# A change to a kernel

A Trainium2 kernel in raw Bass. Each change is traced through the code before it is run; then its result is given, and at the end why.

## The inputs

From the reference program:

~~~python
kernel_name = 'mk_macaron_d1_jaxref_r8_a5b7fc'
~~~

The reference program's inputs, by name, type and shape:

~~~text
L0_attn_x: float32 [1, 1024, 256]
L0_attn_Wq: float32 [256, 256]
L0_attn_Wk: float32 [256, 256]
L0_attn_Wv: float32 [256, 256]
L0_attn_Wo: float32 [256, 256]
L0_attn_norm_w: float32 [256]
L0_ffn_gate_w: float32 [16, 256]
L0_ffn_sgate_w: float32 [1, 256]
L0_ffn_w13: float32 [16, 352, 256]
L0_ffn_w2: float32 [16, 256, 176]
L0_ffn_shared_gate_up_w: float32 [1408, 256]
L0_ffn_shared_down_w: float32 [256, 704]
~~~

## The kernel

This version passes the check below. Parts that the changes do not touch are left out, as marked.

~~~python
import math
from contextlib import ExitStack
import numpy as np
import concourse.bass as bass
from concourse import mybir
F32 = mybir.dt.float32
F32R = mybir.dt.float32r
I32 = mybir.dt.int32
ALU = mybir.AluOpType
ACT = mybir.ActivationFunctionType
AX = mybir.AxisListType
P = 128
N = 1024
D = 256
KD = D // P
NT = N // P
HALF = 512
# ... lines 18 to 28 stand in the diff
NH = 2
LN_EPS, RMS_EPS = 1e-5, 1e-6
TL = (TOPK * N + NE * (P - 1)) // P
# ... lines 32 to 34 left out
RESULTS = TL * P + TOPK * N
NX, NY = 6, 4
# ... lines 37 to 43 stand in the diff
C_TILE = C_SLOT + TL
C_BASE = C_TILE + TL
# ... lines 46 to 53 left out
def macaron(nc, x, w13, w2a, w2b, wsh1, wsh2, wgate, wkqv, woT, normw, consts, out):
    ctx = ExitStack()
    def sb(name, shape, dt=F32):
        return ctx.enter_context(nc.sbuf_tensor(name, shape, dt))
    def sem(name):
        return ctx.enter_context(nc.semaphore(name))
    with ctx:
# ... lines 61 to 66 stand in the diff
        XR = sb("XR", [P, NT, ROW])
        XT = sb("XT", [P, KD, N])
        WH = sb("WH", [P, NE, KD, 2 * FE], F32R)
        with nc.sbuf_tensor("WL", [P, NE, KD, 2 * FE], F32R) as WL:
            pass
        WR_all = sb("WR", [P, NE * KD * 2 * FE])
        WR = WR_all.rearrange("p (e k n) -> p e k n", e=NE, k=KD)
# ... lines 74 to 84 left out
        with nc.sbuf_tensor("W2L", [P, NE, D], F32R) as W2L:
            pass
        W2R_all = sb("W2R", [P, NE * D])
        W2R = W2R_all.rearrange("p (e n) -> p e n", e=NE)
        with nc.sbuf_tensor("W2B", [P, NE, D], F32R) as W2B:
            pass
        W2Q = sb("W2Q", [P, NE, D])
        WS1 = sb("WS1", [P, KD, 2 * NJ - 1, P])
        WS2 = sb("WS2", [P, NJ, D])
        WG = sb("WG", [P, KD, NC])
        WA = aside(KD, 3 * D)
# ... lines 96 to 108 left out
        ex = sb("ex", [P, NT, NE])
# ... lines 110 to 115 left out
        gt = sb("gt", [P, NT, NE])
# ... lines 117 to 124 left out
        vf = sb("vf", [P, TL])
        tab = sb("tab", [P, TL], I32)
# ... lines 127 to 148 stand in the diff
        back_all = WR_all[:, 0:NT * TOPK * D]
        back = back_all.rearrange("p (a n) -> p a n", n=D)
        acb = [back_all[:, t * TOPK * D:(t + 1) * TOPK * D] for t in range(NT)]
        def result_of(t, k):
            return back[:, TOPK * t + k, :]
# ... lines 154 to 157 left out
        V = back[:, NT:2 * NT, :]
# ... lines 159 to 165 left out
        ST = [by_head(back[:, 3 * NT + p, :]) for p in range(3)]
        lf, ls, lm, G = (area(4 * HALF + i * NH * NT, NH * NT).rearrange("p (h t) -> p h t", h=NH) for i in range(4))
        SM = [aside(NH * P) for _ in range(3)]
# ... lines 169 to 172 left out
        ident = cst[:, C_ID:C_ID + P]
# ... lines 174 to 180 left out
        token_row = cst[:, C_TOK:C_TOK + NT]
        s_x = [sem(f"s_x{q}") for q in range(4)]
# ... lines 183 to 189 stand in the diff
        s_lg, s_lgc, s_ex, s_sgx, s_sel, s_rank, s_pos, s_disp, s_last, s_tab, s_chain = (
            sem(n) for n in "s_lg s_lgc s_ex s_sgx s_sel s_rank s_pos s_disp s_last s_tab s_chain".split())
        s_ug, s_uu, s_usi, s_uh, s_u2, s_xsh = (sem(n) for n in "s_ug s_uu s_usi s_uh s_u2 s_xsh".split())
        s_xs = [sem(f"s_xs{i}") for i in range(NX)]
        s_tx, s_xtc, s_l1, s_sil, s_hma, s_hm, s_ht, s_htc, s_hl, s_l2, s_y = (
# ... lines 195 to 201 stand in the diff
            sem("a_" + n) for n in "vp v kg qk c kt sc kv sm u st o ow".split())
        f_sq, f_y, f_ln, f_r = (sem("f_" + n) for n in "sq y ln r".split())
        block = ctx.enter_context(nc.Block())
        def wait(eng, s, v):
            if v > 0:
                eng.wait_ge(s, v)
        def half(h):
            return slice(h * HALF, (h + 1) * HALF)
        def tok(t):
            return slice(t * P, (t + 1) * P)
        def tiles_of(h):
            return slice(HT * h, HT * (h + 1))
        def quarter(q):
            return slice(q * D, (q + 1) * D)
# ... lines 216 to 222 stand in the diff
        def rates_to(c, t):
            return NT // 2 * c + (t // 2 + 1 if c < 2 else t + 1)
        def ups(f, u):
            return (NJ - 1) * (2 * f + u // NJ) + min(u % NJ + 1, NJ - 1)
        def shared_to(f, t):
# ... lines 228 to 239 stand in the diff
                sp.dma_start(X[:, 2 * q:2 * q + 2, :], x[:, 2 * q:2 * q + 2, :]).then_inc(s_x[q], 16)
            load_x(0)
            load_x(1)
            sp.dma_start(cst[:, :], consts).then_inc(s_cst, 16)
            sp.dma_start(WG[:, :, :], wgate).then_inc(s_wg, 16)
            load_x(2)
            load_x(3)
            sp.dma_start(WS1[:, :, 0:4, :], wsh1[:, :, 0:4, :]).then_inc(s_ws, 16)
            sp.dma_start(WS2[:, 0:2, :], wsh2[:, 0:2, :]).then_inc(s_ws, 16)
            sp.wait_ge(s_set, 1)
            sp.dma_start(slots_dram[NE * CAP:, :], zeros[:, :]).then_inc(s_fill, 16)
            sp.dma_start(WS1[:, :, 4:, :], wsh1[:, :, 4:, :]).then_inc(s_ws2, 16)
# ... lines 252 to 261 stand in the diff
            def tails(f):
                sp.wait_ge(s_last, f + 1)
# ... lines 264 to 275 stand in the diff
                sp.wait_ge(s_disp, 16 * NT * TOPK * (f + 1))
# ... lines 277 to 284 stand in the diff
                for i in range(TL - NY, TL):
                    sp.wait_ge(s_ys[i % NY], 16 * stored(f, i))
                for t in range(NT):
                    sp.dma_start(acb[t], by_token[:, t, :]).then_inc(s_acb[t], 16)
# ... lines 289 to 296 left out
        def _(pe):
            def keep_warm(n, bank):
                for _ in range(n):
                    pe.matmul(ps[:, bank, :], warm[:, 0:P], warm[:, :], start=True, stop=True)
            def turned(c, t):
                pe.wait_ge(s_xn, NT * c + t + 1)
                wait(pe, s_xc, NT * c + t - (1 if c < 2 else 0))
                for k in range(KD):
                    mm = pe.transpose(ps[:, t_bank(c, t), k * P:(k + 1) * P], XR[:, t, k * P:(k + 1) * P], ident)
                mm.then_inc(s_tp, 1)
            def logits(f, t):
                pe.wait_ge(s_xc, NT * 2 * f + t + 1)
                for k in range(KD):
                    mm = pe.matmul(ps[:, logits_bank(f, t // HT), t * NC:(t + 1) * NC], XT[:, k, tok(t)], WG[:, k, :], start=k == 0, stop=k == KD - 1)
                if t % HT == HT - 1:
                    mm.then_inc(s_lg, 1)
            def ranks(f, h):
                pe.wait_ge(s_sel, 2 * f + h + 1)
                if h == 1:
                    count = ps[:, 3, RK + NT * NE:RK + NT * NE + NE]
                    pe.matmul(count, ones[:, :], upto[0][:, :, HT - 1], start=True, stop=False)
                    pe.matmul(count, ones[:, :], upto[1][:, :, HT - 1], start=False, stop=True)
                to = ps[:, ranks_bank(f, h), RK + h * HT * NE:RK + (h + 1) * HT * NE]
                pe.matmul(to, ones[:, :], upto[h][:, :, :].rearrange("p e t -> p t e"), start=True, stop=False)
                if h == 1:
                    pe.matmul(to, ones[:, :], spread(upto[0][:, :, HT - 1], 1, HT), start=False, stop=False)
                pe.matmul(to, minus_later, gt[:, tiles_of(h), :].rearrange("p t e -> p (t e)"), start=False, stop=True).then_inc(s_rank, 1)
# ... lines 324 to 340 left out
            def unit_out(f, u):
                h, j = u // NJ, u % NJ
                if u == 0:
                    pe.wait_ge(s_xc, NT * (2 * f + 1))
                if u == NJ:
                    pe.wait_ge(s_last, f + 1)
                if u == FRONT[f]:
                    pe.wait_ge(s_y, TL * (f + 1))
                first, done = j == 0 or u == FRONT[f], j == NJ - 1 or u == FRONT[f] - 1
                pe.wait_ge(s_uh, UNITS * f + u + 1)
                rows = slice(0, LAST if j == NJ - 1 else P)
                for i in range(4):
                    mm = pe.matmul(ps[:, 2 * h + i // 2, i % 2 * D:(i % 2 + 1) * D], Hs[u % 2][rows, tok(i)], WS2[rows, j, :],
                                   start=first and i % 2 == 0, stop=done, skip_group_check=True)
                mm.then_inc(s_u2, 1)
            def slot_turn(f, i):
# ... lines 357 to 359 left out
                wait(pe, s_xtc, TL * f + i - 1)
                wait(pe, s_xl, TL * f + i - 1)
                for k in range(KD):
# ... lines 363 to 370 stand in the diff
                else:
                    pe.wait_ge(s_hm, TL * f + i - 1)
                to = ps[:, 4 + i % 2, 0:2 * FE]
                for k in range(KD):
                    token = xt[i % 2][:, k * P:(k + 1) * P]
# ... lines 376 to 378 left out
                for k in range(KD):
                    mm = pe.matmul(to, xl[i % 2][:, k * P:(k + 1) * P], WH[:, bass.ds(e, 1), k, :].rearrange("p a n -> p (a n)"),
                                   start=False, stop=k == KD - 1)
                mm.then_inc(s_l1, 1)
            def slot_hidden(f, i):
                pe.wait_ge(s_hm, TL * f + i + 1)
                wait(pe, s_hl, TL * f + i - 1)
                for c in range(2):
                    mm = pe.transpose(ps[:, 6 + i % 2, c * P:(c + 1) * P], hm[i % 2][:, c * P:(c + 1) * P], ident)
                mm.then_inc(s_ht, 1)
# ... lines 389 to 397 stand in the diff
                pe.wait_ge(s_htc, TL * f + i + 1)
                to = ps[:, 2 + i % 2, 0:D]
                hi, lo = ht[i % 2], hl[i % 2]
                w2h = W2H[:, bass.ds(e, 1), :].rearrange("p a n -> p (a n)")
                w2l = W2L[:, bass.ds(e, 1), :].rearrange("p a n -> p (a n)")
                pe.matmul(to, hi[:, 0:P], w2h, start=True, stop=False)
                pe.matmul(to, hi[:, 0:P], w2l, start=False, stop=False)
                pe.matmul(to, hi[:, P:2 * P], W2B[:, bass.ds(e, 1), :].rearrange("p a n -> p (a n)"), start=False, stop=False)
# ... lines 406 to 411 stand in the diff
            def ffn(f):
# ... lines 413 to 443 stand in the diff
                    unit_out(f, u - 1)
                unit_out(f, FRONT[f] - 1)
                keep_warm((6, 18)[f], 6)
# ... lines 447 to 461 left out
                unit_in(f, FRONT[f])
                for u in range(FRONT[f] + 1, UNITS):
# ... lines 464 to 469 stand in the diff
                        mm = pe.matmul(ps[:, bank + 2 * h + e, :], WA[:, k, cols + e * P:cols + (e + 1) * P], XT[:, k, half(h)],
                                       start=k == 0, stop=k == KD - 1)
                    mm.then_inc(done, 1)
                def keys_in(h):
# ... lines 474 to 476 left out
                    for e in range(NH):
# ... lines 478 to 483 stand in the diff
                for t in range(2, 4):
                    turned(1, t)
                keys_in(0)
                for e in range(NH):
                    turned(1, 4 + 2 * e)
# ... lines 489 to 493 left out
                for t in range(NT):
                    pe.wait_ge(a_sk, t // 2 + 1)
                    for k in range(KD):
                        mm = pe.matmul(ps[:, t // 2, t % 2 * D:(t % 2 + 1) * D], XT[:, k, tok(t)], WA[:, k, 2 * D:3 * D],
# ... lines 498 to 501 left out
                def turn_k(t):
                    pe.wait_ge(a_kg, t + 1)
                    wait(pe, a_kt, t)
                    for h in range(NH):
                        mm = pe.transpose(ps[:, B_KT, h * P:(h + 1) * P], Kg[t % 2][:, h, :], ident)
# ... lines 507 to 521 left out
                def outputs(t):
# ... lines 523 to 526 left out
                    for h in range(NH):
                        to = ps[:, t % 2, h * P:(h + 1) * P]
                        mm = pe.matmul(to, V[:, t, h * P:(h + 1) * P], SM[t % 3][:, h * P:(h + 1) * P], start=True, stop=t == 0)
                        if t > 0:
                            mm = pe.matmul(to, ST[t % 3][:, h, :], Qd[t % 4][:, h, :], start=False, stop=True)
                    mm.then_inc(a_o, 1)
                def product(t):
# ... lines 534 to 536 left out
                    wait(pe, s_xu, t)
# ... lines 538 to 540 left out
                    for k in range(NH):
# ... lines 542 to 548 stand in the diff
                    if i < NT:
                        scores(i)
                    if i == 0:
# ... lines 552 to 567 stand in the diff
            attention()
            ffn(1)
        @block.scalar
        def _(act):
            chain = [0]
            def rates(c, t, n):
                some = slice(t, t + n)
# ... lines 575 to 578 left out
            def copied(c, t):
                act.wait_ge(s_tp, NT * c + t + 1)
                src = ps[:, t_bank(c, t), 0:D].rearrange("p (k n) -> p k n", k=KD)
                act.activation(XT[:, :, tok(t)], src, ACT.Copy).then_inc(s_xc, 1)
            def norm(c):
                rates(c, 0, 2)
# ... lines 585 to 597 stand in the diff
                sgate = ps[:, logits_bank(f, h), 0:NT * NC].rearrange("p (t c) -> p t c", c=NC)[:, tiles_of(h), NE]
                act.activation(sgt[:, tiles_of(h)], sgate, ACT.Exp, scale=-1.0).then_inc(s_sgx, 1)
            def unit(f, u):
                act.wait_ge(s_ug, UNITS * f + u + 1)
                wait(act, s_uh, UNITS * f + u - 1)
                rows = slice(0, LAST if u % NJ == NJ - 1 else P)
                act.activation(Sg[u % 2][rows, :], ps[rows, 4 + u % 2, :], ACT.Silu).then_inc(s_usi, 1)
            def slots(f):
                def turned(i):
                    act.wait_ge(s_tx, TL * f + i + 1)
                    wait(act, s_l1, TL * f + i - 1)
                    act.activation(xt[i % 2], ps[:, i % 2, 0:D], ACT.Copy).then_inc(s_xtc, 1)
                def silu(i):
                    act.wait_ge(s_l1, TL * f + i + 1)
                    wait(act, s_hm, TL * f + i - 1)
                    act.activation(sg[i % 2], ps[:, 4 + i % 2, 0:FE], ACT.Silu).then_inc(s_sil, 1)
                def hidden(i):
                    act.wait_ge(s_ht, TL * f + i + 1)
                    wait(act, s_l2, TL * f + i - 1)
# ... lines 617 to 627 stand in the diff
                    if i + 1 < TL:
                        turned(i + 1)
                    if 1 <= i <= TL:
                        hidden(i - 1)
# ... lines 632 to 649 stand in the diff
                        act.wait_ge(s_we[e // 4], 16)
                    act.activation(WH[:, e, :, :], WR[:, e, :, :], ACT.Copy).then_inc(s_wh, 1)
# ... lines 652 to 660 stand in the diff
                        part2(u)
                slots(f)
                for u in range(FRONT[f], UNITS):
                    unit(f, u)
            def attention():
# ... lines 666 to 680 left out
                def decays(q):
                    act.wait_ge(a_A, q + 1)
                    a = A[:, :, quarter(q)]
                    some = slice(max(2 * q, 1), 2 * q + 2)
# ... lines 685 to 697 left out
                def outputs(t):
                    act.wait_ge(a_o, t + 1)
                    wait(act, f_y, t - 3)
                    out_t = ps[:, t % 2, 0:NH * P].rearrange("p (h n) -> p h n", h=NH)
                    act.activation(OT[t % 4][:, :, :], out_t, ACT.Copy).then_inc(a_ow, 1)
                def rms(t):
                    act.wait_ge(f_y, t + 1)
                    act.activation(rl[:, t:t + 1], ps[:, B_Y, D:D + 1], ACT.Ln, bias=eps_rms[:, :], scale=1.0 / D).then_inc(f_ln, 1)
# ... lines 706 to 712 stand in the diff
                    if 1 <= i < NT:
                        state(i)
                    if 1 <= i <= NT:
# ... lines 716 to 721 stand in the diff
                logs(1)
# ... lines 723 to 729 left out
                step(2)
# ... lines 731 to 738 stand in the diff
            act.preload_act_table_set("natural_log_exp_and_others")
# ... lines 740 to 742 left out
        def _(pool):
            def dispatch(f):
                for t in range(NT):
                    pool.wait_ge(s_pos, 2 * f + t // HT + 1)
                    for r in range(TOPK):
# ... lines 748 to 754 stand in the diff
                    pool.wait_ge(s_y, TL * f + i + 1)
                    pool.indirect_dma_start(
                        out=results_dram[:, :], out_offset=bass.IndirectOffsetOnAxis(ap=idx[:, i:i + 1], axis=0),
# ... lines 758 to 763 stand in the diff
                pool.wait_ge(a_steps, 4)
                pool.memset(steps[:, :].rearrange("p (c n) -> p c n", n=CH)[:, :, 0], 0.0).then_inc(a_steps, 1)
                def grown(t):
                    pool.wait_ge(a_e, t // 2 + 1)
                    pool.wait_ge(a_K, t // 4 + 1)
                    wait(pool, a_sc, t - 1)
# ... lines 770 to 774 left out
                def squares(t):
                    pool.wait_ge(a_ow, t + 1)
                    wait(pool, f_y, t - 1)
                    pool.tensor_tensor(Os[t % 2], OT[t % 4][:, :, :], OT[t % 4][:, :, :], ALU.mult).then_inc(f_sq, 1)
                for i in range(NT + 3):
# ... lines 780 to 782 left out
                    if i >= 3:
# ... lines 784 to 789 stand in the diff
            for at in (0, RB):
                pool.memset(W2Q[at + RB // 2:at + RB, :, :], 0.0).then_inc(s_w2z, 1)
# ... lines 792 to 799 left out
        def _(dve):
            chain = [0]
            def link(ins):
                chain[0] += 1
                ins.then_inc(s_chain, 1)
                dve.wait_ge(s_chain, chain[0])
            def experts(a):
                return spread(a, 2, NE)
            def stats(c, t):
# ... lines 809 to 816 left out
                link(dve.bn_stats(st6[:, t, :], X[:, t, :]))
                dve.bn_aggr(mv[:, t, :], st6[:, t, :]).then_inc(s_mv, 1)
            def scale(c, t):
# ... lines 820 to 834 stand in the diff
                    dve.wait_ge(s_uu, ups(f, u))
                wait(dve, s_u2, UNITS * f + u - 1)
                if u % NJ < NJ - 1:
                    ins = dve.tensor_tensor(Hs[u % 2], ps[:, 6 + u % 2, :], Sg[u % 2], ALU.mult)
# ... lines 839 to 865 stand in the diff
            def shared_sums(f, h, units):
                dve.wait_ge(s_u2, UNITS * f + units)
                for i in range(4):
                    shared_sum(4 * h + i)
            def softmax(f, h):
                some = tiles_of(h)
                dve.wait_ge(s_lg, 2 * f + h + 1)
                logit = ps[:, logits_bank(f, h), 0:NT * NC].rearrange("p (t c) -> p t c", c=NC)[:, some, 0:NE]
                link(dve.tensor_reduce(t1[:, some], logit, AX.X, ALU.max))
                dve.tensor_tensor(lg[:, some, :], logit, experts(t1[:, some]), ALU.subtract).then_inc(s_lgc, 1)
            def choose(f, h):
                some = tiles_of(h)
# ... lines 878 to 884 left out
                kth = experts(m8[:, some, TOPK - 1])
                dve.tensor_tensor(gt[:, some, :], pr[:, some, :], kth, ALU.is_gt)
                link(dve.tensor_tensor(eq, pr[:, some, :], kth, ALU.is_equal))
                dve.tensor_reduce(t1[:, some], gt[:, some, :], AX.X, ALU.add)
                link(dve.tensor_tensor_scan(ce.rearrange("p t e -> p (t e)"), scan_e,
# ... lines 890 to 900 stand in the diff
                dve.tensor_tensor(XR[:, some, R_ID:R_ID + NE], ce, experts(token_row[:, some]), ALU.add)
            def gates(f, h):
                some = tiles_of(h)
                dve.wait_ge(s_sgx, 2 * f + h + 1)
                link(dve.tensor_scalar(t2[:, some], sgt[:, some], 1.0, 2.0, ALU.add, ALU.mult))
                link(dve.reciprocal(gate[:, some], t2[:, some]))
            def places(f, h):
                some = tiles_of(h)
                dve.wait_ge(s_rank, 2 * f + h + 1)
                rank = ps[:, ranks_bank(f, h), RK + h * HT * NE:RK + (h + 1) * HT * NE].rearrange("p (t e) -> p t e", e=NE)
                link(dve.tensor_tensor(lg[:, some, :], rank, spread(base1, 1, HT), ALU.add))
                link(dve.tensor_tensor(ex[:, some, :], lg[:, some, :], gt[:, some, :], ALU.mult))
                for t in range(HT * h, HT * (h + 1)):
                    ins = dve.max(m8[:, t, :], ex[:, t, :])
                link(ins)
                dve.tensor_scalar(pos[:, some, :], m8[:, some, 0:TOPK], -1.0, None, ALU.add).then_inc(s_pos, 1)
            def counts(f):
                dve.wait_ge(s_rank, 2 * f + 2)
                count = ps[:, 3, RK + NT * NE:RK + NT * NE + NE]
                link(dve.tensor_scalar(ti[:, :], count, float(P - 1), None, ALU.add))
                dve.scalar_tensor_tensor(last_row[:, :], count, -1.0, base1, ALU.add, ALU.add).then_inc(s_last, 1)
                link(dve.tensor_scalar(ti[:, :], ti[:, :], 7, None, ALU.logical_shift_right))
                link(dve.tensor_copy(tf[:, :], ti[:, :]))
                dve.tensor_tensor_scan(cum[:, :], ones[:, 0:NE], tf[:, :], 0.0, ALU.mult, ALU.add)
                link(dve.tensor_scalar(tf[:, :], tf[:, :], float(-2 * NE), float(CAP // P * 2 * NE + 1), ALU.mult, ALU.add))
# ... lines 926 to 936 left out
            def slots(f):
# ... lines 938 to 951 left out
                def turned(i):
                    dve.wait_ge(s_htc, TL * f + i + 1)
                    wait(dve, s_l2, TL * f + i - 1)
                    dve.tensor_tensor(hl[i % 2], ps[:, 6 + i % 2, 0:2 * P], ht[i % 2].bitcast(F32), ALU.subtract).then_inc(s_hl, 1)
# ... lines 956 to 965 left out
                for i in range(TL + 1):
# ... lines 967 to 972 left out
                        twice(i)
# ... lines 974 to 1025 stand in the diff
                slots(f)
            def attention():
                for h in range(2):
                    dve.wait_ge(a_s2, 2 * h + 2)
                    dve.tensor_scalar(K[:, :, half(h)], E1[:, :, half(h)], -1.0, 1.0, ALU.mult, ALU.add).then_inc(a_K, 1)
# ... lines 1031 to 1059 left out
                def summed(t):
# ... lines 1061 to 1065 left out
                    else:
                        dve.wait_ge(a_u, t)
                        for h in range(NH):
                            ins = dve.scalar_tensor_tensor(U[t % 2][:, h, :], U[(t - 1) % 2][:, h, :], G[:, h, t:t + 1], kv[:, h, :],
                                                           ALU.mult, ALU.add)
                        ins.then_inc(a_u, 1)
                def added(t):
# ... lines 1073 to 1078 left out
                for i in range(NT + 4):
# ... lines 1080 to 1085 left out
                    if i < 2:
                        sums(i + 2)
# ... lines 1088 to 1113 stand in the diff
                behind(1, t)
def layout(inputs):
    a = {k: np.asarray(v) for k, v in inputs.items()}
    def tiles(w):
        return np.ascontiguousarray(w.reshape(-1, P, w.shape[1]).transpose(1, 0, 2))
    w13, w2 = a["L0_ffn_w13"], a["L0_ffn_w2"]
# ... lines 1120 to 1160 left out
~~~

## The check

Each version is built for the chip and then run in the instruction-level simulator with its race detector on. The run must end, and the outputs must be finite and agree with the reference within bounds. A version can fail by a data race, a semaphore race, a deadlock, NaN or inf, wrong values, a read of memory that it has not written, or a refusal by the build. The simulator fills memory that was never written with NaN and refuses most reads of bytes that still belong to an earlier tile. The race detector takes semaphore waits and drains, with what follows from them, as order. Queue order serves between TensorE's matmuls and transposes, except in the row-tile case below; on another engine it does not order a compute instruction's write after an earlier compute instruction's read, whatever the distance. It also counts as data races, when nothing orders them, two engines on one PSUM bank and 32-partition quadrant, reads included; two matmuls from different row tiles of one tiling mode into one bank and quadrant; and two Pool instructions in which different Q7 cores both read or both write the same 16 partitions, the cores being counted from each operand's start partition. A wait on an engine's compute instruction covers its earlier compute instructions. Most reads of SBUF or PSUM bytes last written under another tensor's name are refused, padding included.

## Change 1, to the kernel above

~~~diff
--- before.py
+++ after.py
@@ -18,11 +18,12 @@
 NE, TOPK = 16, 4
 FE, FS = 176, 704
 KE = FE // 2
-PARTED = {1: (0, 2), 2: (2, 6), 3: (6, 10), 4: (10, 14), 5: (14, NE)}
+PARTED = {1: (0, 4), 2: (4, 8), 3: (8, 12), 4: (12, NE)}
 FA, RB = P, P // 2
 FB = FE - FA
 W2_STEP = 4
-PARTED2 = {5: (0, 4), 6: (4, 12), 7: (12, NE)}
+PARTED2_FIRST = 5
+PARTED2 = {6: (0, 8), 7: (8, NE)}
 HM = FA + 2 * RB
 NC = NE + 1
 CH = 64
@@ -37,7 +38,9 @@
 NJ = 6
 LAST = FS - (NJ - 1) * P
 UNITS = 2 * NJ
-FRONT = (8, 10)
+FRONT = (8, 9)
+BEHIND = ({0: (8, 9), 2: (10,), 3: (11,)}, {0: (9, 10), 2: (11,)})
+PUT_BY = (8, 14, 20, 26, 32)
 HT = NT // 2
 SHARED = NT + NT // 2
 C_ID, C_TRI, C_LE, C_SE, C_ST, C_SLOT = 0, 128, 384, 512, 512 + HT * NE, 512 + 2 * HT * NE
@@ -61,6 +64,8 @@
         ps = ctx.enter_context(nc.psum_tensor("ps", [P, 8, HALF], F32))
         slots_dram = nc.dram_tensor("slots", [SLOTS, ROW], F32, kind="Internal").ap()
         results_dram = nc.dram_tensor("results", [RESULTS, D], F32, kind="Internal").ap()
+        wl_dram = nc.dram_tensor("wl", [P, NE, KD, 2 * FE], F32, kind="Internal").ap()
+        w2l_dram = nc.dram_tensor("w2l", [P, NE, D], F32, kind="Internal").ap()
         by_token = results_dram[TL * P:, :].rearrange("(p t k) n -> p t (k n)", t=NT, k=TOPK)
         cst = sb("cst", [P, C_ALL])
         X = sb("X", [P, NT, D])
@@ -127,22 +132,24 @@
         first_row = sb("first_row", [P, TL], I32)
         last_row = sb("last_row", [P, NE], I32)
         idx = sb("idx", [P, TL], I32)
+        AR_HM = 4 * HALF + 2 * FE
+        AR_YS = AR_HM + 2 * HM
         with nc.sbuf_tensor("xt", [P, 2, D], F32R) as xt_all:
             with nc.sbuf_tensor("xl", [P, 2, D], F32R) as xl_all:
                 with nc.sbuf_tensor("ht", [P, 2, D], F32R) as ht_all:
                     with nc.sbuf_tensor("hl", [P, 2, D], F32R) as hl_all:
-                        with nc.sbuf_tensor("w2t", [P, 2, D], F32R) as w2t_all:
-                            pass
-        xt, xl, ht, hl, w2t = ([a[:, h, :] for h in range(2)] for a in (xt_all, xl_all, ht_all, hl_all, w2t_all))
-        AR_HM = 4 * HALF + 2 * FE
-        AR_YS = AR_HM + 2 * HM
+                        with nc.sbuf_tensor("between", [P, AR_YS - 8 * D], F32):
+                            with nc.sbuf_tensor("w2t", [P, W2_STEP, D], F32R) as w2t:
+                                pass
+        xt, xl, ht, hl = ([a[:, h, :] for h in range(2)] for a in (xt_all, xl_all, ht_all, hl_all))
         ar = sb("ar", [P, AR_YS + NY * D])
         def area(at, n):
             return ar[:, at:at + n]
         Sg = [area(h * HALF, HALF) for h in range(2)]
         Hs = [area((2 + h) * HALF, HALF) for h in range(2)]
         sg = [area(4 * HALF + h * FE, FE) for h in range(2)]
-        eq, ce, by_e = (area(4 * HALF + 2 * FE - (3 - i) * HT * NE, HT * NE).rearrange("p (t e) -> p t e", e=NE) for i in range(3))
+        eq, ce = (area(4 * HALF + 2 * FE - (3 - i) * HT * NE, HT * NE).rearrange("p (t e) -> p t e", e=NE) for i in range(2))
+        by_e = area(4 * HALF + 2 * FE - HT * NE, HT * NE).rearrange("p (e t) -> p e t", t=HT)
         hm = [area(AR_HM + h * HM, HM) for h in range(2)]
         xs = [XR[:, i, :] for i in range(NX)]
         ys = [area(AR_YS + i * D, D) for i in range(NY)]
@@ -183,7 +190,7 @@
         s_cst, s_wg, s_ws, s_ws2, s_w2, s_wa, s_wo, s_fill, s_out = (
             sem(n) for n in "s_cst s_wg s_ws s_ws2 s_w2 s_wa s_wo s_fill s_out".split())
         s_we = [sem(f"s_we{q}") for q in range(NE // 4)]
-        s_wh, s_wl, s_xl = (sem(n) for n in "s_wh s_wl s_xl".split())
+        s_wh, s_wl, s_xl, s_keep, s_wlr = (sem(n) for n in "s_wh s_wl s_xl s_keep s_wlr".split())
         s_w2z, s_w2q, s_w2h, s_w2l, s_w2b, s_w2t, s_w2d = (sem(n) for n in "s_w2z s_w2q s_w2h s_w2l s_w2b s_w2t s_w2d".split())
         s_set = sem("s_set")
         s_mv, s_ln, s_rs, s_xn, s_tp, s_xc = (sem(n) for n in "s_mv s_ln s_rs s_xn s_tp s_xc".split())
@@ -195,7 +202,7 @@
             sem(n) for n in "s_tx s_xtc s_l1 s_sil s_hma s_hm s_ht s_htc s_hl s_l2 s_y".split())
         s_ys = [sem(f"s_ys{i}") for i in range(NY)]
         s_acb = [sem(f"s_acb{t}") for t in range(NT)]
-        s_xa, s_xb, s_xu = sem("s_xa"), sem("s_xb"), sem("s_xu")
+        s_xa, s_xb, s_cmb, s_xu = sem("s_xa"), sem("s_xb"), sem("s_cmb"), sem("s_xu")
         a_kp, a_qp, a_sk, a_s2, a_sq, a_q, a_wo = (sem("a_" + n) for n in "kp qp sk s2 sq q wo".split())
         a_steps, a_L, a_K, a_A, a_e = (sem("a_" + n) for n in "steps L K A e".split())
         a_vp, a_v, a_kg, a_qk, a_c, a_kt, a_sc, a_kv, a_sm, a_u, a_st, a_o, a_ow = (
@@ -216,7 +223,7 @@
         def t_bank(c, t):
             return (t % 2, 6 + t % 2, 3)[c]
         def logits_bank(f, h):
-            return 0 if f == 1 and h == 1 else 2
+            return 2 if h == 0 else (5, 0)[f]
         def ranks_bank(f, h):
             return 1 if f == 1 and h == 0 else 3
         B_KT, B_SC, B_KV, B_Y = 4, 5, 6, 7
@@ -228,12 +235,16 @@
             return SHARED * f + (t if t < NT // 2 else t + NT // 2) + 1
         def stored(f, i):
             return len(range(i % NY, TL, NY)) * f + i // NY + 1
+        def by_tensor(f, t):
+            return f == 1 and t >= NT // 2
         PAIRS = ((0, 1), (1,))
         LEFT = ((0, 2), (0, 1, 2))
         def paired(f, t, pair):
-            return len(PAIRS[0]) * NT * min(f, 1) + len(PAIRS[f]) * t + PAIRS[f].index(pair) + 1
+            return 2 * NT * f + len(PAIRS[f]) * t + PAIRS[f].index(pair) + 1
         def added_to(f, t):
-            return len(LEFT[0]) * NT * min(f, 1) + len(LEFT[f]) * (t + 1)
+            if f == 0:
+                return 2 * (t + 1)
+            return 2 * NT + 3 * min(t + 1, NT // 2) + max(t + 1 - NT // 2, 0)
         @block.sync
         def _(sp):
             def load_x(q):
@@ -252,10 +263,10 @@
             sp.dma_start(WS2[:, 2:, :], wsh2[:, 2:, :]).then_inc(s_ws2, 16)
             for e in range(0, NE, 4):
                 sp.dma_start(WR[:, e:e + 4, :, :], w13[e:e + 4].rearrange("e k p n -> p e k n")).then_inc(s_we[e // 4], 16)
+            sp.dma_start(W2R[:, :, :], w2a).then_inc(s_w2, 16)
             sp.wait_ge(s_w2z, 2)
             for at in (0, RB):
                 sp.dma_start(W2Q[at:at + FB, :, :], w2b).then_inc(s_w2q, 16)
-            sp.dma_start(W2R[:, :, :], w2a).then_inc(s_w2, 16)
             def row(of, i):
                 return nc.values_load(of[0:1, i:i + 1], engines=[mybir.EngineType.SP], min_val=0, max_val=NE * CAP,
                                       skip_runtime_bounds_check_because="a row of an expert's, held at the last ones")
@@ -264,12 +275,19 @@
                 for e in range(NE):
                     sp.dma_start(slots_dram[bass.ds(row(last_row, e), P), :], zeros[:, :]).then_inc(s_fill, 16)
             tails(0)
+            def put_by(n):
+                if n < NE // 4:
+                    sp.wait_ge(s_wl, 4 * n + 4)
+                    sp.dma_start(wl_dram[:, 4 * n:4 * n + 4, :, :], WL[:, 4 * n:4 * n + 4, :, :].bitcast(F32)).then_inc(s_keep, 16)
+                else:
+                    sp.wait_ge(s_w2l, NE // W2_STEP)
+                    sp.dma_start(w2l_dram, W2L[:, :, :].bitcast(F32)).then_inc(s_keep, 16)
             for f in range(2):
                 if f == 1:
                     sp.wait_ge(s_xu, NT)
                     for e in range(0, NE, 4):
-                        sp.dma_start(WR[:, e:e + 4, :, :], w13[e:e + 4].rearrange("e k p n -> p e k n")).then_inc(s_we[e // 4], 16)
-                    sp.dma_start(W2R[:, :, :], w2a).then_inc(s_w2, 16)
+                        sp.dma_start(WL[:, e:e + 4, :, :].bitcast(F32), wl_dram[:, e:e + 4, :, :]).then_inc(s_wlr, 16)
+                    sp.dma_start(W2L[:, :, :].bitcast(F32), w2l_dram).then_inc(s_wlr, 16)
                     tails(1)
                 sp.wait_ge(s_tab, f + 1)
                 sp.wait_ge(s_fill, 16 * (1 + NE * (f + 1)))
@@ -277,8 +295,11 @@
                 for i in range(TL):
                     wait(sp, s_hm, TL * f + i - NX + 1)
                     sp.dma_start(xs[i % NX], slots_dram[bass.ds(row(first_row, i), P), :]).then_inc(s_xs[i % NX], 16)
+                    if f == 0 and i in PUT_BY:
+                        put_by(PUT_BY.index(i))
                 sp.wait_ge(s_l1, TL * (f + 1))
                 if f == 0:
+                    sp.wait_ge(s_keep, 16 * len(PUT_BY))
                     sp.dma_start(WA[:, :, :], wkqv).then_inc(s_wa, 16)
                     sp.dma_start(WO[:, :, :], woT).then_inc(s_wo, 16)
                     sp.dma_start(nw[:, :], normw).then_inc(s_wo, 16)
@@ -363,8 +384,10 @@
                     mm = pe.transpose(ps[:, i % 2, k * P:(k + 1) * P], xs[i % NX][:, k * P:(k + 1) * P], ident)
                 mm.then_inc(s_tx, 1)
             def slot_in(f, i, e):
-                if i == 0:
-                    pe.wait_ge(s_wl, NE * (f + 1))
+                if i == 0 and f == 0:
+                    pe.wait_ge(s_wl, NE)
+                if i == 0 and f == 1:
+                    pe.wait_ge(s_wlr, 16 * len(PUT_BY))
                 pe.wait_ge(s_xtc, TL * f + i + 1)
                 if i < 2:
                     pe.wait_ge(s_uh, UNITS * f + FRONT[f])
@@ -389,9 +412,9 @@
             def slot_out(f, i, e):
                 if i == 0:
                     pe.wait_ge(s_w2h, NE // W2_STEP)
-                    pe.wait_ge(s_w2l, NE // W2_STEP * (f + 1))
+                    pe.wait_ge(s_w2l, NE // W2_STEP)
                     pe.wait_ge(s_w2b, NE // W2_STEP)
-                    pe.wait_ge(s_w2d, NE)
+                    pe.wait_ge(s_w2d, NE // W2_STEP)
                 if i < 2:
                     pe.wait_ge(s_xsh, SHARED * f + NT)
                 wait(pe, s_y, TL * f + i - 1)
@@ -406,6 +429,13 @@
                 pe.wait_ge(s_hl, TL * f + i + 1)
                 pe.matmul(to, lo[:, 0:P], w2h, start=False, stop=False)
                 pe.matmul(to, lo[:, P:2 * P], W2B[:, bass.ds(e, 1), :].rearrange("p a n -> p (a n)"), start=False, stop=True).then_inc(s_l2, 1)
+            def added_up(t):
+                pe.wait_ge(s_acb[t], 32)
+                if by_tensor(1, t - 2):
+                    pe.wait_ge(s_xb, added_to(1, t - 2))
+                for k in range(TOPK):
+                    mm = pe.matmul(ps[:, t % 2, 0:D], ident, result_of(t, k), start=k == 0, stop=k == TOPK - 1)
+                mm.then_inc(s_cmb, 1)
             def expert(i):
                 return nc.values_load(tab[0:1, i:i + 1], engines=[mybir.EngineType.PE], min_val=0, max_val=NE - 1,
                                       skip_runtime_bounds_check_because="a count of tiles, held at the last expert's number")
@@ -413,31 +443,25 @@
                 if f == 0:
                     pe.wait_ge(s_cst, 16)
                     pe.wait_ge(s_wg, 16)
-                    for t in range(HT + 1):
-                        if t < HT:
+                    for t in range(NT + 1):
+                        if t < NT:
                             turned(0, t)
                         if t > 0:
                             logits(0, t - 1)
+                    ranks(0, 0)
                     unit_in(0, 0)
-                    ranks(0, 0)
+                    pe.wait_ge(s_sgx, 2)
                     unit_in(0, 1)
-                    for t in range(HT, NT + 1):
-                        if t < NT:
-                            turned(0, t)
-                        if t > HT:
-                            logits(0, t - 1)
-                    unit_out(0, 0)
-                    unit_in(0, 2)
-                    ranks(0, 1)
+                    pe.wait_ge(s_pos, 1)
                 else:
-                    unit_in(1, 0)
-                    ranks(1, 0)
+                    pe.wait_ge(s_xu, NT)
                     unit_in(1, 1)
-                    ranks(1, 1)
+                ranks(f, 1)
+                if f == 1:
                     pe.wait_ge(s_sgx, 4)
                     pe.wait_ge(s_pos, 3)
-                    unit_out(1, 0)
-                    unit_in(1, 2)
+                unit_out(f, 0)
+                unit_in(f, 2)
                 unit_out(f, 1)
                 for u in range(3, FRONT[f]):
                     unit_in(f, u)
@@ -464,6 +488,9 @@
                     unit_in(f, u)
                     unit_out(f, u - 1)
                 unit_out(f, UNITS - 1)
+                for t in range(NT):
+                    if by_tensor(f, t):
+                        added_up(t)
             def attention():
                 def project(h, e, cols, bank, done):
                     for k in range(KD):
@@ -478,6 +505,7 @@
                         project(h, e, 0, 0, a_kp)
                 def query_in(h, e):
                     project(h, e, D, 4, a_qp)
+                keep_warm(10, 4)
                 for t in range(2):
                     turned(1, t)
                 keep_warm(8, 4)
@@ -542,7 +570,7 @@
                         mm = pe.matmul(ps[:, B_Y, D:D + 1], Os[t % 2][:, k, :], ones[:, 0:1], start=k == 0, stop=k == NH - 1)
                     mm.then_inc(f_y, 1)
                 for i in range(NT + 6):
-                    if i < NT:
+                    if i < NT - 1:
                         turn_k(i)
                     if 1 <= i < NT:
                         kv(i - 1)
@@ -552,16 +580,20 @@
                         keep_warm(6, B_Y)
                     if 1 <= i <= NT:
                         outputs(i - 1)
+                    if i >= 6:
+                        logits(1, i - 6)
                     if 2 <= i < NT + 2:
                         product(i - 2)
+                    if i == NT + 3:
+                        ranks(1, 0)
                     if i == 5:
                         pe.wait_ge(a_v, NT // 2)
                     if 5 <= i < NT + 5:
                         turned(2, i - 5)
-                    if i >= 6:
-                        logits(1, i - 6)
+                    if i == NT + 2:
+                        unit_in(1, 0)
                     if i >= NT + 1:
-                        keep_warm(3, B_KV)
+                        keep_warm(3, B_SC)
             pe.wait_ge(s_set, 1)
             keep_warm(6, 3)
             ffn(0)
@@ -585,13 +617,13 @@
                 for q in range(1, 4):
                     copied(c, 2 * q - 2)
                     copied(c, 2 * q - 1)
-                    if c == 0 and 2 * q == HT:
-                        router(0, 0)
                     rates(c, 2 * q, 2)
                 if c > 0:
                     act.preload_act_table(ACT.Sigmoid)
-                for t in range(NT - 2, NT):
-                    copied(c, t)
+                copied(c, NT - 2)
+                if c == 0:
+                    router(0, 0)
+                copied(c, NT - 1)
             def router(f, h):
                 act.wait_ge(s_lgc, 2 * f + h + 1)
                 act.activation(ex[:, tiles_of(h), :], lg[:, tiles_of(h), :], ACT.Exp).then_inc(s_ex, 1)
@@ -617,11 +649,12 @@
                     act.activation(ht[i % 2], ps[:, 6 + i % 2, 0:2 * P], ACT.Copy).then_inc(s_htc, 1)
                 def result(i):
                     act.wait_ge(s_l2, TL * f + i + 1)
+                    if f == 0 and i == 0:
+                        act.wait_ge(s_w2d, NE // W2_STEP)
                     if i >= NY:
                         act.wait_ge(s_ys[i % NY], 16 * stored(f, i - NY))
                     act.activation(ys[i % NY], ps[:, 2 + i % 2, 0:D], ACT.Copy).then_inc(s_y, 1)
                 turned(0)
-                act.wait_ge(s_w2d, NE)
                 for i in range(TL + 2):
                     if i < TL:
                         silu(i)
@@ -632,18 +665,16 @@
                     if i >= 2:
                         result(i - 2)
             def part2(u):
-                some = PARTED2.get(u, (0, 0))
-                for e in range(*some):
-                    if e == 0:
-                        act.wait_ge(s_w2q, 32)
-                    wait(act, s_w2d, e - 1)
-                    act.activation(w2t[e % 2][RB:P, :], W2Q[RB:P, e, :], ACT.Copy).then_inc(s_w2t, 1)
-                for e in range(*some, W2_STEP):
-                    act.activation(W2B[0:RB, e:e + W2_STEP, :], W2Q[0:RB, e:e + W2_STEP, :], ACT.Copy).then_inc(s_w2b, 1)
-                if u == FRONT[0] - 1:
+                if u == PARTED2_FIRST:
                     act.wait_ge(s_w2, 16)
                     for e in range(0, NE, W2_STEP):
                         act.activation(W2H[:, e:e + W2_STEP, :], W2R[:, e:e + W2_STEP, :], ACT.Copy).then_inc(s_w2h, 1)
+                for e in range(*PARTED2.get(u, (0, 0)), W2_STEP):
+                    if e == 0:
+                        act.wait_ge(s_w2q, 32)
+                    wait(act, s_w2d, e // W2_STEP)
+                    act.activation(w2t[RB:P, :, :], W2Q[RB:P, e:e + W2_STEP, :], ACT.Copy).then_inc(s_w2t, 1)
+                    act.activation(W2B[0:RB, e:e + W2_STEP, :], W2Q[0:RB, e:e + W2_STEP, :], ACT.Copy).then_inc(s_w2b, 1)
             def part(u):
                 for e in range(*PARTED.get(u, (0, 0))):
                     if e % 4 == 0:
@@ -652,9 +683,8 @@
             def ffn(f):
                 if f == 0:
                     norm(0)
-                    unit(0, 0)
                 router(f, 1)
-                for u in range(1 - f, FRONT[f]):
+                for u in range(FRONT[f]):
                     unit(f, u)
                     if f == 0:
                         part(u)
@@ -706,7 +736,7 @@
                     act.wait_ge(f_ln, t + 1)
                     act.activation(rr[:, t:t + 1], rl[:, t:t + 1], ACT.Exp, scale=-0.5).then_inc(f_r, 1)
                 def step(i):
-                    if i < NT:
+                    if i < NT - 1:
                         keys(i)
                     if 4 <= i < NT + 4:
                         rates(2, i - 4, 1)
@@ -716,6 +746,8 @@
                         outputs(i - 1)
                     if 5 <= i < NT + 5:
                         copied(2, i - 5)
+                    if i == NT + 1:
+                        router(1, 0)
                     if 2 <= i < NT + 2:
                         rms(i - 2)
                 logs(0)
@@ -731,8 +763,6 @@
                 decays(3)
                 for i in range(3, NT + 5):
                     step(i)
-                    if i == NT + 3:
-                        router(1, 0)
             act.preload_act_table_set("natural_log_exp_and_others")
             act.wait_ge(s_set, 1)
             ffn(0)
@@ -748,7 +778,7 @@
                         pool.indirect_dma_start(
                             out=slots_dram[:, :], out_offset=bass.IndirectOffsetOnAxis(ap=pos[:, t, r:r + 1], axis=0),
                             in_=XR[:, t, :], in_offset=None).then_inc(s_disp, 16)
-                    if f == 1 and t in (2, 5):
+                    if f == 1 and t == HT - 1:
                         pool.wait_ge(s_disp, 16 * TOPK * (NT * f + t + 1))
             def results(f):
                 for i in range(TL):
@@ -758,6 +788,7 @@
                         in_=ys[i % NY], in_offset=None).then_inc(s_ys[i % NY], 16)
             def attention():
                 pool.wait_ge(s_l1, TL)
+                pool.wait_ge(s_keep, 16 * len(PUT_BY))
                 for a in range(3):
                     pool.memset(SM[a][:, :], 0.0).then_inc(a_steps, 1)
                 pool.memset(steps[:, :], 1.0).then_inc(a_steps, 1)
@@ -784,6 +815,8 @@
                         squares(i - 3)
             def add_pairs(f):
                 for t in range(NT):
+                    if by_tensor(f, t):
+                        continue
                     pool.wait_ge(s_acb[t], 16 * (f + 1))
                     for a in PAIRS[f]:
                         pool.tensor_tensor(result_of(t, 2 * a), result_of(t, 2 * a), result_of(t, 2 * a + 1), ALU.add).then_inc(s_xa, 1)
@@ -820,15 +853,15 @@
                 dve.wait_ge(s_rs, rates_to(c, t))
                 dve.wait_ge(s_mv, NT * c + t + 1)
                 dve.tensor_scalar(XR[:, t, 0:D], X[:, t, :], mv[:, t, 0:1], rstd[:, t:t + 1], ALU.subtract, ALU.mult).then_inc(s_xn, 1)
-            def norm(c, tiles, added):
-                for t in tiles:
+            def norm(c, added):
+                for t in range(NT):
                     added(t)
                     stats(c, t)
-                    if t > tiles[0] and t % 2 == 0:
+                    if t >= 2 and t % 2 == 0:
                         scale(c, t - 2)
                         scale(c, t - 1)
-                scale(c, tiles[-1] - 1)
-                scale(c, tiles[-1])
+                scale(c, NT - 2)
+                scale(c, NT - 1)
             def unit(f, u):
                 dve.wait_ge(s_usi, UNITS * f + u + 1)
                 if u % NJ < NJ - 1:
@@ -839,27 +872,21 @@
                 else:
                     ins = dve.tensor_tensor(Hs[u % 2][0:LAST, :], ps[LAST:P, 4 + u % 2, :], Sg[u % 2][0:LAST, :], ALU.mult)
                 ins.then_inc(s_uh, 1)
-            def part(f, u):
+            def part(u):
                 for e in range(*PARTED.get(u, (0, 0))):
-                    if f == 0:
-                        dve.wait_ge(s_wh, e + 1)
-                    elif e % 4 == 0:
-                        dve.wait_ge(s_we[e // 4], 32)
+                    dve.wait_ge(s_wh, e + 1)
                     dve.tensor_tensor(WL[:, e, :, :], WR[:, e, :, :], WH[:, e, :, :].bitcast(F32), ALU.subtract).then_inc(s_wl, 1)
-            def part2(f, u):
-                if f == 0:
-                    for e in range(*PARTED2.get(u, (0, 0))):
-                        dve.wait_ge(s_w2t, e + 1)
-                        dve.tensor_tensor(W2B[RB:P, e, :], W2Q[RB:P, e, :], w2t[e % 2][RB:P, :].bitcast(F32),
-                                          ALU.subtract).then_inc(s_w2d, 1)
-                if u == FRONT[f] - 1:
+            def part2(u):
+                if u == PARTED2_FIRST:
                     for e in range(0, NE, W2_STEP):
-                        if f == 0:
-                            dve.wait_ge(s_w2h, e // W2_STEP + 1)
-                        elif e == 0:
-                            dve.wait_ge(s_w2, 32)
+                        dve.wait_ge(s_w2h, e // W2_STEP + 1)
                         some = slice(e, e + W2_STEP)
                         dve.tensor_tensor(W2L[:, some, :], W2R[:, some, :], W2H[:, some, :].bitcast(F32), ALU.subtract).then_inc(s_w2l, 1)
+                for e in range(*PARTED2.get(u, (0, 0)), W2_STEP):
+                    dve.wait_ge(s_w2t, e // W2_STEP + 1)
+                    some = slice(e, e + W2_STEP)
+                    dve.tensor_tensor(W2B[RB:P, some, :], W2Q[RB:P, some, :], w2t[RB:P, :, :].bitcast(F32),
+                                      ALU.subtract).then_inc(s_w2d, 1)
             def shared_sum(t):
                 dve.scalar_tensor_tensor(X[:, t, :], ps[:, t // 2, t % 2 * D:(t % 2 + 1) * D], gate[:, t:t + 1],
                                          X[:, t, :], ALU.mult, ALU.add).then_inc(s_xsh, 1)
@@ -890,11 +917,10 @@
                                             eq.rearrange("p t e -> p (t e)"), 0.0, ALU.mult, ALU.add))
                 link(dve.tensor_tensor(lg[:, some, :], ce, experts(t1[:, some]), ALU.add))
                 link(dve.scalar_tensor_tensor(ex[:, some, :], lg[:, some, :], float(TOPK), eq, ALU.is_le, ALU.mult))
+                dve.tensor_tensor(by_e.rearrange("p e t -> p t e"), gt[:, some, :], ex[:, some, :], ALU.add)
                 link(dve.tensor_tensor(gt[:, some, :], gt[:, some, :], ex[:, some, :], ALU.add))
-                link(dve.tensor_copy(by_e.rearrange("p t e -> p (t e)").rearrange("p (e t) -> p e t", t=HT),
-                                     gt[:, some, :].rearrange("p t e -> p e t")))
                 dve.tensor_tensor_scan(upto[h][:, :, :].rearrange("p e t -> p (e t)"), scan_t,
-                                       by_e.rearrange("p t e -> p (t e)"), 0.0, ALU.mult, ALU.add).then_inc(s_sel, 1)
+                                       by_e.rearrange("p e t -> p (e t)"), 0.0, ALU.mult, ALU.add).then_inc(s_sel, 1)
                 dve.scalar_tensor_tensor(XR[:, some, R_CF:R_CF + NE], pr[:, some, :], 0.5, gt[:, some, :], ALU.mult, ALU.mult)
                 link(dve.tensor_tensor_scan(ce.rearrange("p t e -> p (t e)"), scan_e,
                                             gt[:, some, :].rearrange("p t e -> p (t e)"), 0.0, ALU.mult, ALU.add))
@@ -974,52 +1000,40 @@
                     if 1 <= i <= TL:
                         turned(i - 1)
             def combine(f, t):
-                dve.wait_ge(s_acb[t], 16 * (f + 1))
-                for n, k in enumerate(LEFT[f]):
-                    if k // 2 in PAIRS[f]:
-                        dve.wait_ge(s_xa, paired(f, t, k // 2))
-                    if n > 0:
-                        dve.wait_ge(s_xb, added_to(f, t) - len(LEFT[f]) + n)
-                    dve.tensor_tensor(X[:, t, :], X[:, t, :], result_of(t, k), ALU.add).then_inc(s_xb, 1)
+                if by_tensor(f, t):
+                    dve.wait_ge(s_cmb, t - NT // 2 + 1)
+                    dve.tensor_tensor(X[:, t, :], ps[:, t % 2, 0:D], X[:, t, :], ALU.add).then_inc(s_xb, 1)
+                else:
+                    dve.wait_ge(s_acb[t], 16 * (f + 1))
+                    for n, k in enumerate(LEFT[f]):
+                        if k // 2 in PAIRS[f]:
+                            dve.wait_ge(s_xa, paired(f, t, k // 2))
+                        if n > 0:
+                            dve.wait_ge(s_xb, added_to(f, t) - len(LEFT[f]) + n)
+                        dve.tensor_tensor(X[:, t, :], X[:, t, :], result_of(t, k), ALU.add).then_inc(s_xb, 1)
                 if t >= NT // 2:
                     dve.wait_ge(s_u2, UNITS * (f + 1))
                     dve.wait_ge(s_xb, added_to(f, t))
                     shared_sum(t)
             def behind(f, t):
-                for u in range(FRONT[f] + 2 * t, min(FRONT[f] + 2 * t + 2, UNITS)):
+                for u in BEHIND[f].get(t, ()):
                     unit(f, u)
                 combine(f, t)
             def ffn(f):
-                if f == 0:
-                    unit(0, 0)
-                    softmax(0, 1)
-                    choose(0, 1)
-                    gates(0, 1)
-                    unit(0, 1)
-                    unit(0, 2)
-                    places(0, 1)
-                    counts(0)
-                    part(0, 1)
-                    part(0, 2)
-                else:
-                    softmax(1, 1)
-                    places(1, 0)
-                    choose(1, 1)
-                    unit(1, 0)
-                    places(1, 1)
-                    gates(1, 0)
-                    gates(1, 1)
-                    unit(1, 1)
-                    unit(1, 2)
-                    counts(1)
-                    part(1, 1)
-                    part(1, 2)
-                for u in range(3, FRONT[f]):
+                softmax(f, 1)
+                choose(f, 1)
+                unit(f, 0)
+                places(f, 1)
+                counts(f)
+                gates(f, 0)
+                gates(f, 1)
+                for u in range(1, FRONT[f]):
                     unit(f, u)
                     if u == 4:
                         tables(f)
-                    part(f, u)
-                    part2(f, u)
+                    if f == 0:
+                        part(u)
+                        part2(u)
                     if u == NJ:
                         shared_sums(f, 0, NJ)
                 shared_sums(f, 1, FRONT[f])
@@ -1088,26 +1102,27 @@
                         values(i + 2)
                     if 3 <= i < NT + 3:
                         stats(2, i - 3)
+                    if i == NT + 2:
+                        choose(1, 0)
                     if i >= 4:
                         scale(2, i - 4)
+                    if i == NT + 1:
+                        softmax(1, 0)
                     if i == NT + 2:
-                        softmax(1, 0)
-                choose(1, 0)
+                        places(1, 0)
             dve.memset(zeros[:, :], 0.0)
             dve.memset(warm[:, :], 0.0)
             dve.memset(ones[:, :], 1.0)
             dve.memset(eps_ln[:, :], LN_EPS)
             dve.memset(eps_rms[:, :], RMS_EPS)
             dve.memset(one[:, :], 1.0).then_inc(s_set, 1)
-            norm(0, range(HT), lambda t: None)
+            norm(0, lambda t: None)
             dve.wait_ge(s_cst, 16)
             softmax(0, 0)
             choose(0, 0)
-            gates(0, 0)
             places(0, 0)
-            norm(0, range(HT, NT), lambda t: None)
             ffn(0)
-            norm(1, range(NT), lambda t: behind(0, t))
+            norm(1, lambda t: behind(0, t))
             attention()
             ffn(1)
             for t in range(NT):
~~~

### Trace

1. Hunks in order.
- PARTED/PARTED2 regrouped, PARTED2_FIRST=5, FRONT=(8,9), BEHIND and PUT_BY added.
- wl_dram and w2l_dram are added. w2t becomes one four-expert buffer under ys. by_e becomes [P,e,t].
- s_keep, s_wlr, s_cmb are new. logits_bank h=1 is (5,0)[f].
- by_tensor is new, paired and added_to are rewritten. SP saves WL/W2L and reloads them.
- PE: slot_in/slot_out waits, added_up, a new ffn head, and in attention turn_k, logits, ranks, unit_in and warm-up banks move.
- ACT: router(0,0) and router(1,0) move, part2 is regrouped, keys(7) is dropped.
- Pool: one dispatch wait, a keep wait, skipped pairs.
- DVE: norm, parts, choose, combine, ffn and attention are reordered.

2. Start of f=0. Is there a cycle between norm and router? ACT issues `copied(c, NT - 2)`, then router(0,0), which waits s_lgc 1. DVE gives that after scale(0,7), which needs rates(6,2), issued earlier on ACT. PE logits(0,3) needs s_xc 4, and copies 0..5 come before the last rates. Then copied(0,7) runs and PE turned(0,7) needs s_xn 8 and s_xc 6. The chain moves.

3. Banks at that time. Transposes use 0/1, logits 2 then 5, ranks 3. unit_in(0,0) writes 4 and 6. unit_in(0,1) writes 5, behind `pe.wait_ge(s_sgx, 2)`. Router(0,1) needs s_lgc 2, so both readers of bank 5 are done. ranks(0,1) rewrites bank 3 behind s_pos 1, after the DVE read of rank. unit_out(0,0) uses banks 0/1 behind s_xc 8. unit_out(0,6) reaches bank 3 behind s_last 1.

4. DVE then runs softmax(0,1), choose(0,1), unit(0,0), places(0,1). PE's ranks(0,1) needs s_sel 2, s_sgx 2 and s_pos 1, none of which depends on unit(0,0). ACT unit(0,0) follows router(0,1). No cycle.

5. choose: is the unlinked copy safe? `dve.tensor_tensor(by_e..., gt, ex)` reads gt, and the linked instruction next to it writes gt in place. No wait separates read and write, and the check's wording does not take DVE queue order for a write after a read. Against that, counts contains exactly this form: the unlinked `tensor_tensor_scan(cum, ones, tf...)` is followed at once by `tensor_scalar(tf, tf...)`, and the starting version is stated to pass with the detector on. The two forms are the same in engine, adjacency and extent. Values are safe, because both stream the same elements and the older instruction leads. This stays a residual risk. The link covers the by_e write before the scan reads it.

6. W2 split. ACT at u=5 copies W2H and DVE subtracts into W2L, which shares its place with W2R. At u=6: chunk 0 waits s_w2q 32 and writes w2t; chunk 1 waits s_w2d 1, which DVE gives in part2(6) after s_w2t 1. At u=7 chunk 2 waits s_w2d 2 and chunk 3 waits 3. Totals are four each, matching `NE // W2_STEP`. DVE inputs both start at partition 64.

7. Where is w2t? xt, xl, ht, hl take 8*256=2048 elements, "between" takes 2912-2048=864, so w2t starts at 2912 = AR_YS and takes 1024 = four ys. result(0) waits s_w2d 4 before the first ys write, so the overlay is ordered. ys is then read only under ar's name.

8. Saving WL. At i=8,14,20,26 SP waits s_wl 4,8,12,16, and at 32 s_w2l 4. All come from DVE before its slots. TL=47, so all five are issued and s_keep reaches 80. SP waits 80 before the weights of attention and before the acb loads that overwrite WL's bytes under the name WR. Pool waits 80 before SM.

9. Reload. SP waits s_xu 8, then five DMAs into WL and W2L under those names bring s_wlr to 80, and PE waits 80 at slot 0 of f=1. slot_out follows on PE. Full totals are waited, so sharing the semaphore is sound. Both sides are seen as F32, so no cast is asked of the SP queue. The DVE had already rounded these bytes. Does a builder check want an F32R-typed producer for an F32R matmul operand? The Trainium skill does not say, so risk H remains.

10. Attention tail, numbers with NT=8. PE i=9: logits(1,3) gives s_lg 3, then product(7), turned(2,4). DVE i=9: stats(2,6), scale(2,5), softmax(1,0). ACT i=9: rates(2,5), copied(2,4), router(1,0), then rms(7). Could DVE's added before softmax need rms(7)? That holds only if added(7) sits at i=9. Its call is left out; stats(2,i-3) fits added(i-3), which needs only rms(6). No cycle shows.

11. DVE i=10: choose(1,0) needs s_ex 3, scale(2,6), then places(1,0) needs s_rank 3. PE i=10: logits(1,4), turned(2,5), unit_in(1,0). PE i=11: logits(1,5) needs copied(2,5) of ACT step 10, then ranks(1,0) needs s_sel 3. All are available before places. turned(2,6) comes after ranks, and its scale(2,6) precedes places. Closed.

12. Banks there: unit_in(1,0) writes 4 and 6. turn_k and kv end at t=6; outputs(7) at i=8 consumes what came from them. Warm-up moved from 6 to 5, whose scores(7) were consumed through SM by outputs(7). Bank 7 waits for `pe.wait_ge(s_xu, NT)` before unit_in(1,1). ranks(1,0) in bank 1 follows the copying of outputs(7), which product(7) needs.

13. Dropping turn_k(7) also drops its wait a_kg 8. scores(7) reads Kg[1]; its waits are left out, and a_qk exists. Not decidable from print. kv(7) was never issued, so no transposed key 7 is needed.

14. Combine. f=0: two adds per tile, added_to(0,7)=16. f=1: 19,22,25,28, then 29..32. paired(1,t)=16+t+1, and Pool skips t≥4. added_up(4) writes bank 0 and added_up(5) bank 1, last used by slot transposes already read before the last slot_in. added_up(6) waits s_xb 29, so combine(4) has read bank 0; added_up(7) waits 30. DVE waits s_cmb t-3. Identity and results are both F32. Shared tails sit in banks 2/3.

15. Units behind: f=0 does 8..11, f=1 does 9,10,11, each once and before the s_u2 wait at t=4. Unit 9 uses banks 5/7, freed by s_htc/s_hl 47 (94 in f=1) and the last hm. Dispatch with one wait at t=3 has 16 outstanding instead of 12, while f=0 allows 32.

16. Weighing: no printed line gives a certain fault. The riskiest new access is PE's read of reloaded WL/W2L, closed by `pe.wait_ge(s_wlr, 16 * len(PUT_BY))` behind the s_keep 80 wait. What remains is the unlinked gt read, the F32-typed reload and the hidden wait of scores(7). The forecast is a pass.

Verdict before the run: it passes the check (chance of passing: 70 in 100).

### Result

The version passed the check. It also gave the right result on a Trainium2 chip.

## Why change 1 passed

A near version read memory that it had not written, or went out of bounds:

~~~text
RuntimeError: Attempt to read data for sbuf tensor WR (id: 12) accessed memory that's potentially conflicting with
  - WL (line 75, 
~~~

From that version to this one:

~~~diff
--- before.py
+++ after.py
@@ -279,14 +279,14 @@
                 if n < NE // 4:
                     sp.wait_ge(s_wl, 4 * n + 4)
-                    sp.dma_start(wl_dram[:, 4 * n:4 * n + 4, :, :], WR[:, 4 * n:4 * n + 4, :, :]).then_inc(s_keep, 16)
+                    sp.dma_start(wl_dram[:, 4 * n:4 * n + 4, :, :], WL[:, 4 * n:4 * n + 4, :, :].bitcast(F32)).then_inc(s_keep, 16)
                 else:
                     sp.wait_ge(s_w2l, NE // W2_STEP)
-                    sp.dma_start(w2l_dram, W2R[:, :, :]).then_inc(s_keep, 16)
+                    sp.dma_start(w2l_dram, W2L[:, :, :].bitcast(F32)).then_inc(s_keep, 16)
             for f in range(2):
                 if f == 1:
                     sp.wait_ge(s_xu, NT)
                     for e in range(0, NE, 4):
-                        sp.dma_start(WR[:, e:e + 4, :, :], wl_dram[:, e:e + 4, :, :]).then_inc(s_wlr, 16)
-                    sp.dma_start(W2R[:, :, :], w2l_dram).then_inc(s_wlr, 16)
+                        sp.dma_start(WL[:, e:e + 4, :, :].bitcast(F32), wl_dram[:, e:e + 4, :, :]).then_inc(s_wlr, 16)
+                    sp.dma_start(W2L[:, :, :].bitcast(F32), w2l_dram).then_inc(s_wlr, 16)
                     tails(1)
                 sp.wait_ge(s_tab, f + 1)
~~~

The easiest break is the new save and reload of the residual weights. WL and WR occupy the same bytes: WL's context closes before `WR_all` is allocated. `part` writes the bytes last under the name WL, with `dve.tensor_tensor(WL[:, e, :, :], ...)`, and W2L over W2R follows the same pattern.

The rule that decides comes from the check: most reads of SBUF or PSUM bytes last written under another tensor's name are refused. The save obeys it with `WL[:, 4 * n:4 * n + 4, :, :].bitcast(F32)` and `W2L[:, :, :].bitcast(F32)`. The near version saved from `WR[...]` and `W2R[:, :, :]`, and its message names a read of WR conflicting with WL; among the lines that differ, only the save reads WR.

Its reload wrote WR and W2R, while `slot_in` and `slot_out` read WL and W2L. With only the saves mended, those reads would have been refused too (not run). The bitcast keeps the DMA an F32 copy, so no cast arises on the SP queue.

Order holds too. Each save follows `sp.wait_ge(s_wl, 4 * n + 4)` or the s_w2l wait. SP and Pool wait for s_keep 80 before the weight, result and SM writes. PE waits for s_wlr 80, the full count of five DMAs.

The trace in hindsight. The forecast was right. Steps 8 and 9 carry most of it: order by s_keep 80 and s_wlr 80, and a reload "under those names". Step 8 never checks the name under which the save reads, which is where the near version fell. Step 16 credits the wait, which gives order but not the name.

Step 5 is false in "the same in engine, adjacency and extent": gt's part has 4*16 = 64 elements per partition, the tf scan 16. It also leans on the passing code.

The result settles as passing the unlinked gt read, the F32-typed reload and scores(7). Steps 10 and 13 rested on left-out lines, step 10 partly on a guess about `added`.

To carry over. When a change saves and reloads a buffer that is overlaid on another tensor, check that the save reads under the name of the last writer and that the reload writes under the name its consumers read, separately from the semaphore order.
